# A change to a kernel

A Trainium2 kernel in raw Bass for eight cores. Each change is traced through the code before it is run; then its result is given, and at the end why.

## The inputs

From the reference program:

~~~python
kernel_name = 'mk_conv_seq_d2_conv_nchw64_r2_8c1685'
~~~

The reference program's inputs, by name, type and shape, before any split over the cores:

~~~text
x: float32 [32, 32, 32, 32]
L0_conv_pe_g: float32 [32]
L0_conv_pe_b: float32 [32]
L0_conv_norm1_g: float32 [2, 32]
L0_conv_norm1_b: float32 [2, 32]
L0_conv_qkv_w: float32 [2, 32, 96]
L0_conv_qkv_b: float32 [2, 96]
L0_conv_proj_w: float32 [2, 32, 32]
L0_conv_proj_b: float32 [2, 32]
L0_conv_rpb: float32 [2, 225, 8]
L0_conv_norm2_g: float32 [2, 32]
L0_conv_norm2_b: float32 [2, 32]
L0_conv_fc1_w: float32 [2, 32, 64]
L0_conv_fc1_b: float32 [2, 64]
L0_conv_fc2_w: float32 [2, 64, 32]
L0_conv_fc2_b: float32 [2, 32]
L1_conv_Wg: float32 [16, 32]
L1_conv_bg: float32 [16]
L1_conv_Wz: float32 [32, 16]
L1_conv_bz: float32 [32]
~~~

## The kernel

This version passes the check below. Parts that the changes do not touch are left out, as marked.

~~~python
from contextlib import ExitStack
import numpy as np
import concourse.bass as bass
from concourse import mybir
F32 = mybir.dt.float32
F32R = mybir.dt.float32r
ACT = mybir.ActivationFunctionType
ALU = mybir.AluOpType
AX_X = mybir.AxisListType.X
P = 128
CORES = 8
C, SIDE = 32, 32
QUAD = P // C
IMGS = QUAD
TOK = SIDE * SIDE
WS, SHIFT, NH = 8, 4, 8
# ... lines 17 to 24 left out
UNITS0 = (SIDE // WS) * (SIDE // (2 * WS))
# ... lines 26 to 81 left out
def beside(cols):
# ... lines 83 to 86 left out
    return np.concatenate(list(cols.values()), 1), spans
# ... lines 88 to 119 left out
def build(nc, x, consts, spans, weights, places, biases, out):
    ctx = ExitStack()
    with ctx:
# ... lines 123 to 126 left out
        ps = ctx.enter_context(nc.psum_tensor("ps", [P, 8, HALF], F32))
        xa = sb("xa", [P, TOK])
        xb = sb("xb", [P, TOK])
# ... lines 130 to 184 left out
        hn = sb("hn", [P, TOK])
# ... lines 186 to 201 left out
        p_set, p_mask, s_onehot, s_ind, s_gw, s_bq0 = [sem(n) for n in (
            "p_set", "p_mask", "s_onehot", "s_ind", "s_gw", "s_bq0")]
# ... lines 204 to 206 left out
        s_wset, s_gain, s_lvl, s_level, s_byr = [sem(n) for n in "s_wset s_gain s_lvl s_level s_byr".split()]
        (s_cen, s_al, s_sq, s_var, s_ln, s_rstd, s_norm, s_aff, s_f1, s_gelu, s_half, s_f2, s_mres) = [
            [sem(f"s_{n}{h}") for h in range(HALVES)]
            for n in "cen al sq var ln rstd norm aff f1 gelu half f2 mres".split()]
        (a_hs, a_qk, a_v, a_q32, a_k32, a_qm, a_kb, a_qx, a_vx, a_mx, a_red, a_mt, a_mxx, a_s, a_exp,
         a_pv, a_nd, a_den, a_ld, a_rden, a_ots, a_pr, a_res, a_kbd) = [sem("a_" + n) for n in (
             "hs qk v q32 k32 qm kb qx vx mx red mt mxx s exp pv nd den ld rden ots pr res kbd".split())]
        (n_hi, n_lo, n_mx, n_red, n_m8, n_mt, n_cr, n_g, n_gv, n_s, n_exp, n_pv, n_y, n_z, n_nd, n_rcp, n_tmp,
         n_res, n_zero) = [sem("n_" + n) for n in (
             "hi lo mx red m8 mt cr g gv s exp pv y z nd rcp tmp res zero".split())]
# ... lines 217 to 221 left out
        def after(eng, signal, count):
            if count > 0:
                eng.wait_ge(signal, count)
# ... lines 225 to 238 left out
        def centred(pe, n, h, src):
            for j in range(QUAD):
                at = quarter(n, h, j)
                for i in range(QUAD):
                    r = slice(C * i, C * i + C)
                    mm = nc.tensor.matmul(centres[C * j:C * j + C, i], centre[r, r], src[r, at:at + P], start=True, stop=True)
            mm.then_inc(s_cen[h], 1)
        def variances(pe, n, h):
            pe.wait_ge(s_sq[h], n + 1)
            for i in range(QUAD):
                for j in range(QUAD):
                    r = slice(C * j, C * j + C)
                    mm = nc.tensor.matmul(spreads[C * i:C * i + C, j], share[r], sq[r, h, i * P:(i + 1) * P],
                                          start=True, stop=True)
            mm.then_inc(s_var[h], 1)
# ... lines 254 to 260 left out
        def centred_pairs(pe, n, h, src):
            for c in range(2):
                for j in range(QUAD):
                    at = quarter(n, h, j)
                    for i in (2 * c, 2 * c + 1):
                        r = slice(C * i, C * i + C)
                        mm = nc.tensor.matmul(ps[C * j:C * j + C, 2 + i % 2, P * c:P * c + P], centre[r, r], src[r, at:at + P],
# ... lines 268 to 286 left out
        def logs_pairs(act, n, h):
            act.wait_ge(s_var[h], n + 1)
            nc.scalar.activation(lnv[:, h].rearrange("p (c b t) -> p c b t", c=2, b=2), two_banks(2 * P), ACT.Ln,
                                 bias=const("eps")).then_inc(s_ln[h], 1)
        def aligned(h):
            return ps[:, 2 + h, :]
        def centred_aligned(pe, h):
            nc.tensor.matmul(aligned(h), centre, half_cols(xa, h), start=True, stop=True).then_inc(s_al[h], 1)
        def keep_clock(bank, n):
            for _ in range(n):
                nc.tensor.matmul(ps[:, bank, 0:P], centre, centre, start=True, stop=True)
        def squares(act, n, h):
            act.wait_ge(s_cen[h], n + 1)
            nc.scalar.activation(sq[:, h].rearrange("p (i t) -> p i t", i=QUAD), centres, ACT.Square).then_inc(s_sq[h], 1)
        def logs(act, n, h):
            act.wait_ge(s_var[h], n + 1)
            nc.scalar.activation(lnv[:, h].rearrange("p (j t) -> p j t", j=QUAD), spreads, ACT.Ln,
                                 bias=const("eps")).then_inc(s_ln[h], 1)
        def reciprocals(act, n, h):
            act.wait_ge(s_ln[h], n + 1)
            after(act, s_norm[h], n)
            nc.scalar.activation(rs[:, h], lnv[:, h], ACT.Exp, scale=-0.5).then_inc(s_rstd[h], 1)
        def deviations(act, n, h):
            logs(act, n, h)
            reciprocals(act, n, h)
        def normalised(dve, n, h, src, dst):
            dve.wait_ge(s_rstd[h], n + 1)
            at = quarter(n, h, 0)
            count = min(HALF, TOK - at)
            for first, to, size in ((at, 0, count), (0, count, HALF - count)):
                if size:
                    o = slice(h * HALF + to, h * HALF + to + size)
                    op = nc.vector.tensor_tensor(dst[:, o], src[:, first:first + size], rs[:, h, to:to + size], ALU.mult)
            op.then_inc(s_norm[h], 1)
        def embedded(dve, h):
            dve.wait_ge(s_al[h], 1)
            dve.wait_ge(s_rstd[h], 1)
            nc.vector.scalar_tensor_tensor(half_cols(xa, h), aligned(h), v("pe_g"), rs[:, h], ALU.mult, ALU.mult)\
                .then_inc(s_norm[h], 1)
            dve.wait_ge(s_norm[h], 1)
            nc.vector.tensor_scalar(half_cols(xa, h), half_cols(xa, h), v("pe_b"), None, ALU.add).then_inc(s_aff[h], 1)
# ... lines 328 to 334 left out
        def expand(pe, blk, h):
            pe.wait_ge(s_norm[h], 2 * blk + 3)
            for i in range(QUAD):
                for f in range(2):
                    r, o = slice(C * i, C * i + C), C * ((i + f) % QUAD)
                    at = 3 * C + C * f
                    mm = nc.tensor.matmul(hidden(h, f)[o:o + C], level[r, blk, at:at + C], half_cols(hn, h)[r],
                                          start=True, stop=True)
            mm.then_inc(s_f1[h], 1)
# ... lines 344 to 347 left out
        def contract(pe, blk, h):
            pe.wait_ge(s_gelu[h], 2 * blk + 2)
            for first in range(2):
                for i in range(QUAD):
                    for part in range(2):
                        f = (first + part) % 2
                        g = C * ((i + f) % QUAD)
                        mm = nc.tensor.matmul(folded(blk, h)[C * i:C * i + C, part], v(f"r2{blk}")[g:g + C, C * f:C * f + C],
                                              ge[g:g + C, h, f, part * (HALF // 2):(part + 1) * (HALF // 2)],
                                              start=(first == 0), stop=(first == 1))
                if first == 0:
                    mm.then_inc(s_half[h], 1)
                    pe.wait_ge(s_half[h], blk + 1)
            mm.then_inc(s_f2[h], 1)
        def mlp_residual(dve, blk, h):
            dve.wait_ge(s_f2[h], blk + 1)
            if blk == 1:
                for part in range(2):
                    at = (h * HALF + part * (HALF // 2) + SHIFT * SIDE) % TOK
                    pieces = [(at, 0, min(HALF // 2, TOK - at))]
                    if at + HALF // 2 > TOK:
                        pieces.append((0, TOK - at, at + HALF // 2 - TOK))
                    for first, to, size in pieces:
                        own = xb[:, first:first + size]
                        op = nc.vector.scalar_tensor_tensor(own, folded(blk, h)[:, part, to:to + size], v("f2b1"), own, ALU.add, ALU.add)
                op.then_inc(s_mres[h], 1)
                return
            for part in range(2):
                o = slice(h * HALF + part * (HALF // 2), h * HALF + (part + 1) * (HALF // 2))
                bank, from_rows, to_rows = [t.rearrange("p (y x) -> p y x", x=SIDE) for t in (folded(blk, h)[:, part], xa[:, o], xb[:, o])]
                for x0, x1, tx in ((SHIFT, SIDE, 0), (0, SHIFT, SIDE - SHIFT)):
                    op = nc.vector.scalar_tensor_tensor(to_rows[:, :, tx:tx + x1 - x0], bank[:, :, x0:x1], v("f2b0"),
                                                        from_rows[:, :, x0:x1], ALU.add, ALU.add)
            op.then_inc(s_mres[h], 1)
# ... lines 382 to 394 left out
        def last_of_block(u):
            return u % UNITS0 == UNITS0 - 1
# ... lines 397 to 399 left out
            return ps[:, bank, at:at + P].rearrange("p (w n) -> p w n", w=2)
        def masked_kind(u):
            if u < UNITS0:
                return None
            it, k = divmod(u % UNITS0, 2)
            return (1, 2)[k] if it == SIDE // WS - 1 else (None, 0)[k]
        def bias_query_loads(u):
            return 16 * ((0, 0) if u < UNITS0 else (2, 4) if u < 2 * UNITS0 - 2 else (4, 8))[u % 2]
        def pairs(tile, b, a):
# ... lines 409 to 415 stand in the diff
            def values(u, b, keyed):
                pe.wait_ge(a_hs, u + 1)
                pe.wait_ge(a_k32, keyed)
# ... lines 419 to 426 stand in the diff
                pe.wait_ge(a_hs, u + 1)
                after(pe, a_k32, u)
                after(pe, a_qx, u)
                after(pe, a_vx, u if u <= u0 + 1 or u == late_tokens else u - 1)
                after(pe, a_res, u - 3 if u == end - 1 else u - 4)
                nc.tensor.matmul(ps[:, 0, 0:P], wq[:, blk].rearrange("p i c -> p (i c)"), hs[:, u % 3, :], start=True, stop=True)
                nc.tensor.matmul(ps[:, 0, 2 * P:3 * P], wk[:, blk].rearrange("p i c -> p (i c)"), hs[:, u % 3, :],
                                 start=True, stop=True).then_inc(a_qk, 1)
            def max_scores(u, b, at):
                t = TILES[at]
                if at == 0:
                    pe.wait_ge(a_qm, u + 1)
                    pe.wait_ge(a_kb, 2 * u + 1)
                    after(pe, s_biask[b], bias_query_loads(u))
                if at == 0 and u < 2:
                    pe.wait_ge(s_bk0[b], 32)
                if at == 2:
                    pe.wait_ge(a_kb, 2 * u + 2)
                    if u == u0:
                        pe.wait_ge(a_kbd, blk + 1)
                after(pe, a_red, 4 * u + at - 1)
                nc.tensor.matmul(ps[:, 2 + at % 2, :], qm[:, b, t].rearrange("p j n -> p (j n)"),
                                 kbx[:, b, t].rearrange("p h m -> p (h m)"), start=True, stop=True).then_inc(a_mx, 1)
            def exp_scores(u, b, within):
                pe.wait_ge(a_k32, u + 1)
                pe.wait_ge(a_qx, u + 1)
                after(pe, a_exp, 4 * u)
# ... lines 454 to 474 left out
            def sums(u, b):
                pe.wait_ge(a_exp, 4 * u + 4)
# ... lines 477 to 481 left out
                        for g in range(4):
                            h = 2 * g + e
                            mm = nc.tensor.matmul(po[32 * g:32 * g + 32, WTOK * i:WTOK * i + WTOK], vx[:, b, i, h, :],
                                                  ex[:, b, i, WTOK * h:WTOK * h + WTOK], start=(e == 0), stop=(e == 1))
                mm.then_inc(a_pv, 1)
            def denominators(u, b):
                pe.wait_ge(a_nd, u + 1)
                nc.tensor.matmul(pdn, const("shift"), nd[:, b].rearrange("p i n -> p (i n)"),
                                 start=True, stop=True).then_inc(a_den, 1)
            def project(u, b, valued):
                pe.wait_ge(a_ots, u + 1)
                pe.wait_ge(a_vx, valued)
                if not last_of_block(u):
                    after(pe, a_res, u)
                for w in range(2):
                    for i in range(IMGS):
                        mm = nc.tensor.matmul(ppr(u)[C * i:C * i + C, w, :], wp[:, blk, w, :], ots[:, b, i, :],
                                              start=True, stop=True)
                mm.then_inc(a_pr, 1)
            def first_half_norm(part):
                if part == 0:
                    pe.wait_ge(a_res, u0 + n // 2)
                    pe.wait_ge(a_mxx, end - 1)
# ... lines 505 to 510 stand in the diff
                    centred_pairs(pe, 3, 1, xb)
                else:
# ... lines 513 to 518 stand in the diff
            ahead(1)
            max_scores(u0, 0, 2)
            max_scores(u0, 0, 3)
            queries_keys(u0 + 1, 1)
            ahead(2)
            for u in range(u0, end):
                b = u % 2
                late = u >= end - 3
# ... lines 527 to 532 stand in the diff
                    exp_scores(u, b, lambda part: None)
                if late:
                    pe.wait_ge(a_qx, min(u + 2, end))
                    project(u - 2, b, u + 1)
# ... lines 537 to 543 stand in the diff
                    pe.wait_ge(s_ln[0], mlp + 1)
                if waiting:
# ... lines 546 to 559 stand in the diff
                sums(u, b)
                if waiting:
                    queries_keys(u + 2, b)
                if u - 2 >= u0 and not late:
                    project(u - 2, b, min(u + 2, end))
# ... lines 565 to 582 stand in the diff
            def queries(u, b):
                act.wait_ge(a_qk, u + 1)
                after(act, a_qm, u - 1)
                after(act, a_qx, u - 1)
                nc.scalar.activation(q32[:, b], pq, ACT.Identity, bias=fold(blk, 0)).then_inc(a_q32, 1)
            def keys(u, b):
                after(act, a_s, 4 * u - 4)
                after(act, a_kb, 2 * u - 2)
                if u == u0 + 2:
                    act.wait_ge(a_kbd, blk + 1)
                nc.scalar.activation(k32[:, b], pk, ACT.Identity, bias=fold(blk, 1)).then_inc(a_k32, 1)
# ... lines 594 to 601 left out
            def exps(u, b, i):
                after(act, a_pv, u - 1)
                act.wait_ge(a_s, 4 * u + i + 1)
                nc.scalar.activation(ex[:, b, i, :], ps[:, EXP_BANKS[i], :], ACT.Exp).then_inc(a_exp, 1)
            def values(u, b):
                act.wait_ge(a_v, u + 1)
                after(act, a_pv, u - 1)
                if u == u0:
                    act.wait_ge(a_qx, u + 1)
                for w in range(2):
                    r = slice(64 * w, 64 * w + 64)
                    for e in range(2):
                        at = 8 * e + HD * w
                        op = nc.scalar.activation(
                            vx[r, b].rearrange("p i (g e) c -> p i g e c", e=2)[:, :, :, e, at:at + HD],
                            pvv[r, :, :, e], ACT.Copy)
                op.then_inc(a_vx, 1)
            def sums_copy(u, b):
# ... lines 620 to 629 stand in the diff
                    .then_inc(a_rden, 1)
            queries(u0, 0)
            keys(u0, 0)
            max_queries(u0, 0)
            ahead(0)
            values(u0, 0)
            ahead(1)
            queries(u0 + 1, 1)
            keys(u0 + 1, 1)
            max_queries(u0 + 1, 1)
# ... lines 640 to 642 left out
            for u in range(u0, end):
                b = u % 2
                waiting = blk == 1 and u == u0
                if u == end - 2:
                    squares_pairs(act, mlp, 0)
                if waiting:
                    squares_pairs(act, 3, 1)
                for i in range(IMGS):
                    if i == 2 and u == end - 2:
                        logs_pairs(act, mlp, 0)
                    if i == 2 and waiting:
                        logs_pairs(act, 3, 1)
                    exps(u, b, i)
                if u == end - 2:
# ... lines 657 to 672 stand in the diff
                    max_queries(u + 2, b)
                if u == end - 2:
                    for f in range(2):
# ... lines 676 to 686 stand in the diff
            end = u0 + n
            def first_keys(u):
                dve.wait_ge(a_k32, u + 1)
                after(dve, a_mx, 4 * u)
                r = slice(64, P)
                for w in range(2):
                    op = nc.vector.scalar_tensor_tensor(
                        pairs(kbx, 0, 1)[r, w], pk[r, w].unsqueeze(1).broadcast_to([64, NH, WTOK]), fold(blk, 1)[r],
                        head8[r].unsqueeze(2).broadcast_to([64, NH, WTOK]), ALU.add, ALU.mult)
                op.then_inc(a_kbd, 1)
            def spread(u, b):
                dve.wait_ge(a_k32, u + 1)
# ... lines 699 to 722 left out
            def residual(u):
                it, b = divmod(u - u0, 2)
                dve.wait_ge(a_pr, u + 1)
                for w in range(2):
                    window = ppr(u)[:, w, :].rearrange("p (r s) -> p r s", s=WS)
                    for r, count, y in strip(blk, it):
                        at = rows[:, y:y + count, 16 * b + 8 * w:16 * b + 8 * w + 8]
                        op = nc.vector.scalar_tensor_tensor(at, window[:, r:r + count], fold(blk, 3), at,
                                                            ALU.add, ALU.add)
                op.then_inc(a_res, 1)
            first_keys(u0)
            spread(u0, 0)
            ahead(0)
            for at in range(4):
                maxima(u0, 0, at)
            max_spread(u0, 0)
            ahead(1)
            for u in range(u0, end):
                b = u % 2
                if u0 <= u - 3 and u < end - 2:
# ... lines 743 to 748 stand in the diff
                    for at in range(4):
                        if u == end - 2 and at == 3:
                            normalised(dve, mlp, 0, tokens, hn)
                        maxima(u + 1, 1 - b, at)
                        if u == u0 and at == 0:
                            ahead(2)
# ... lines 755 to 771 stand in the diff
            def stage(u, it, keyed):
                pool.wait_ge(s_norm[half_of(blk, u)], norm + 1)
                pool.wait_ge(a_kb, keyed)
                after(pool, a_qk, u - 2)
                after(pool, a_v, u - 2)
                x = 16 * (u % 2)
                for w in range(2):
                    window = hs[:, u % 3, 64 * w:64 * w + 64].rearrange("p (r s) -> p r s", s=WS)
                    for r, count, y in strip(blk, it):
                        op = nc.gpsimd.tensor_copy(window[:, r:r + count],
                                                   rows[:, y:y + count, x + 8 * w:x + 8 * w + 8])
                op.then_inc(a_hs, 1)
            def spread(u, b, staged):
                pool.wait_ge(a_k32, u + 1)
                after(pool, a_mx, 4 * u - 4)
                pool.wait_ge(a_hs, staged)
                after(pool, a_ots, u - 3)
                for a in range(1 if u == u0 else 2):
                    r = slice(64 * a, 64 * a + 64)
                    nc.gpsimd.tensor_tensor(
                        pairs(kbx, b, a)[r], k32[r, b].unsqueeze(2).broadcast_to([64, 2, NH, WTOK]),
                        head8[r].unsqueeze(1).unsqueeze(3).broadcast_to([64, 2, NH, WTOK]), ALU.mult)\
                        .then_inc(a_kb, 2 if u == u0 else 1)
            def normalise(u, b, spreads):
                pool.wait_ge(a_kb, 2 * spreads)
                pool.wait_ge(a_rden, u + 1)
                pool.wait_ge(a_nd, u + 1)
                nc.gpsimd.tensor_tensor(ots[:, b], nd[:, b], rden[:, b], ALU.mult).then_inc(a_ots, 1)
# ... lines 800 to 808 left out
            def unit(i, k, inside):
# ... lines 810 to 818 left out
                else:
                    pool.wait_ge(a_kb, keyed)
                between(u - u0)
# ... lines 822 to 864 left out
        def weights_pool(pool, blk):
            own = img4.unsqueeze(2).broadcast_to([P, QUAD, C])
            pool.wait_ge(s_level, blk + 1)
            for n, w in enumerate((wq, wk, wv)):
                op = nc.gpsimd.tensor_tensor(w[:, blk], level[:, blk, C * n:C * n + C].unsqueeze(1).broadcast_to([P, QUAD, C]),
                                             own, ALU.mult)
            op.then_inc(s_wset, 1)
# ... lines 872 to 911 left out
        def bias_high(act, blk):
            act.wait_ge(s_byk[blk], 32)
            nc.scalar.activation(bst[:, blk], byk[:, blk], ACT.Copy).then_inc(s_byhi, 1)
        def bias_low(dve, blk):
            dve.wait_ge(s_byhi, blk + 1)
            nc.vector.tensor_tensor(bst[64:P, blk], byk[64:P, blk], bst[64:P, blk].bitcast(F32), ALU.subtract).then_inc(s_bst, 1)
# ... lines 918 to 933 left out
        def value_weights(pool):
            pool_settle(pool, nc.gpsimd.tensor_tensor(wg1[:], v("wg"), const("gone"), ALU.add))
            pool_settle(pool, nc.gpsimd.tensor_copy(wghi[:], wg1[:]))
            pool_settle(pool, nc.gpsimd.tensor_tensor(wglo[:], wg1[:], wghi[:].bitcast(F32), ALU.subtract))
            gp = const("gpart")
            nc.gpsimd.tensor_scalar(wgt[:], wghi[:].bitcast(F32), gp[:, 0:1], 0.0, ALU.mult, ALU.add)
            pool_settle(pool, nc.gpsimd.tensor_scalar(wgu[:], wglo[:].bitcast(F32), gp[:, 1:2], 0.0, ALU.mult, ALU.add))
            nc.gpsimd.tensor_tensor(gw[:], wgt[:], wgu[:], ALU.add).then_inc(s_gw, 1)
        def split(dve, h):
            dve.wait_ge(s_mres[h], 2)
            for first, count, to in turned(h):
                at = h * HALF + to
                op = nc.vector.tensor_copy(hi4[:, at:at + count], xb[:, first:first + count])
            op.then_inc(n_hi, 1)
            dve.wait_ge(n_hi, h + 1)
            for first, count, to in turned(h):
                at = h * HALF + to
                op = nc.vector.tensor_tensor(lo4[:, at:at + count], xb[:, first:first + count],
                                             hi4[:, at:at + count].bitcast(F32), ALU.subtract)
            op.then_inc(n_lo, 1)
        BLOCKS = TOK // P
        PARTS = HALVES * IMGS
        LEAD = 16
        SCORES = BLOCKS * PARTS
        QUEUED = BLOCKS // 2
        ROWS_AT, VALUES_AT = 10, 12
        SUMS_LAG, COPY_AT, FINISH_AT = 3, 11, 14
        STEPS = SCORES + LEAD + FINISH_AT + 4
        py = ps[:, 6, :]
# ... lines 963 to 965 left out
        AHEAD = QUEUED
# ... lines 967 to 969 left out
        def one_of(step, every, count):
            i, rest = divmod(step, every)
# ... lines 972 to 975 left out
        def first_operands(copy, h, which, signal):
            at = slice(h * HALF, (h + 1) * HALF)
            for dst, n, part in which:
                op = copy(dst[C * n:C * n + C, 0, at], part[0:C, at].bitcast(F32))
            op.then_inc(signal, 1)
        def nl_tensor(pe):
            def max_scores(m):
                i, s = divmod(m, 2 * BLOCKS)
                if s == 0:
                    pe.wait_ge(n_ops[i], OPERANDS)
                if m in (AHEAD, BLOCKS):
                    for signal in n_first:
                        pe.wait_ge(signal, 1 + m // BLOCKS)
                after(pe, n_red, m - 2)
                scores(ps[:, m % 3, :], lop[0:P - 1], rop[0:P - 1], i, *block_and_half(m)).then_inc(n_mx, 1)
            def max_scores_ahead(m):
                max_scores(m)
# ... lines 993 to 998 left out
            def values(i):
                pe.wait_ge(n_cr, 2 * i + 1)
                for m in range(BLOCKS):
                    mm = nc.tensor.matmul(pg[:, m, :], lop[:, i, m * P:(m + 1) * P], gw[:], start=True, stop=True)
                mm.then_inc(n_g, 1)
            def exp_scores(e):
                u, nb = divmod(e, BLOCKS)
                if nb == 0:
                    pe.wait_ge(n_c[u], 16)
                after(pe, n_exp, e - 2)
                scores(ps[:, 3 + e % 3, :], lop, rop, u // 2, nb, u % 2).then_inc(n_s, 1)
# ... lines 1010 to 1030 left out
            def rest():
                for step in range(STEPS):
                    e = step - LEAD
                    if AHEAD <= step < SCORES:
                        max_scores(step)
                    if AHEAD <= step < LEAD:
                        keep_clock(3, 1)
                    if 0 <= e < SCORES:
                        exp_scores(e)
                    if (q := one_of(e - SUMS_LAG - QUEUED + 1, QUEUED, 2 * PARTS)) is not None:
                        sums(q // 2, q % 2)
                    if (u := one_of(step - ROWS_AT, BLOCKS, PARTS)) is not None:
                        max_rows(u)
                    if (i := one_of(step - VALUES_AT, 2 * BLOCKS, IMGS)) is not None:
                        values(i)
                    if (u := one_of(e - FINISH_AT, BLOCKS, PARTS)) is not None:
                        finish(u)
            return max_scores_ahead, rest
# ... lines 1049 to 1055 left out
        def nl_vector(dve):
# ... lines 1057 to 1069 left out
            def invert_sums(u, part):
                at = part * P // 2
                if part == 0:
                    dve.wait_ge(n_nd, u + 1)
                    after(dve, n_tmp, u - 1)
                nc.vector.reciprocal(rcp[:, u % 2, at:at + P // 2], nd2[:, u % 2, P + at:P + at + P // 2])\
                    .then_inc(n_rcp, 1)
# ... lines 1077 to 1079 left out
                nc.vector.reciprocal(rcp[:, u % 2, :], pden).then_inc(n_rcp, 1)
                dve.wait_ge(n_rcp, 2 * u + 1)
                dve.wait_ge(n_res, u)
                nc.vector.tensor_tensor(tmp[:, u % 2, :], pnum, rcp[:, u % 2, :], ALU.mult).then_inc(n_tmp, 1)
                dve.wait_ge(n_tmp, u + 1)
                dve.wait_ge(n_xq[u], 16 * QUAD)
                dve.wait_ge(n_out[u % 2], 16 * QUAD * (u // 2))
                add_tokens(nc.vector, u).then_inc(n_res, 1)
            def rest():
                split(dve, 1)
# ... lines 1090 to 1096 stand in the diff
                        if (u := one_of(step - LEAD - FINISH_AT - 1 - 2 * part, BLOCKS, PARTS - 1)) is not None:
                            invert_sums(u, part)
                finish_last(PARTS - 1)
            return maxima, rest
        def nl_scalar(act):
            def shift_rows(u):
                act.wait_ge(n_mt, u + 1)
                nc.scalar.activation(cr[:, u % 2, :], pm, ACT.Copy).then_inc(n_cr, 1)
            def copy_values(i):
                act.wait_ge(n_g, i + 1)
# ... lines 1107 to 1117 left out
            for part in ((rop, 0, hi4), (rop, 1, hi4)), ((lop, 0, hi4),):
                first_operands(lambda out, at: nc.scalar.activation(out, at, ACT.Copy), 1, part, n_first[1])
            for step in range(STEPS):
                e = step - LEAD
# ... lines 1122 to 1125 left out
                if (u := one_of(step - ROWS_AT, BLOCKS, PARTS)) is not None:
                    shift_rows(u)
                if (i := one_of(step - VALUES_AT, 2 * BLOCKS, IMGS)) is not None:
# ... lines 1129 to 1148 left out
        def nl_sync(sp):
            def operands(i, at=slice(0, TOK)):
                r = slice(C * i, C * i + C)
                for dst, parts in ((lop, (hi4, lo4, hi4)), (rop, (hi4, hi4, lo4))):
                    for n, part in enumerate(parts):
                        sp.dma_start(dst[C * n:C * n + C, i, at].bitcast(F32), part[r, at].bitcast(F32)).then_inc(n_ops[i], 16)
# ... lines 1155 to 1159 left out
            def beside(u):
                i = u // 2
                for q in range(QUAD):
                    y = image_rows(u, q)
                    sp.dma_start(xq[C * q:C * q + C, u, :], xb[C * i:C * i + C, y * SIDE:y * SIDE + P]).then_inc(n_xq[u], 16)
# ... lines 1165 to 1188 left out
        TOTAL = 2 * UNITS0
# ... lines 1190 to 1194 left out
        def _(sp):
# ... lines 1196 to 1210 left out
            sp.wait_ge(a_mx, 4 * UNITS0)
# ... lines 1212 to 1221 left out
            for n in range(2):
                sp.wait_ge(n_out[n], 16 * QUAD * PARTS // 2)
        @block.gpsimd
        def _(pool):
            pool_settle(pool, attention_zeros(pool))
            pool.wait_ge(s_const, CONST_LOADED)
            pool.wait_ge(s_wts, 16)
            for blk in range(2):
                gains(pool, blk)
            bias_by_query(pool)
# ... lines 1232 to 1237 stand in the diff
                pool.wait_ge(s_late, 16)
                pool.wait_ge(a_kb, 2 * UNITS0)
                pool.wait_ge(a_hs, UNITS0)
                pool.wait_ge(a_ots, u - 1)
                for n, kind in enumerate(((PLAIN, RIGHT), (BELOW, BOTH))[u - (UNITS0 - 2)]):
# ... lines 1243 to 1254 stand in the diff
                    pool.wait_ge(a_kb, 2 * min(UNITS0 + u + 3, 2 * UNITS0))
                    pool.wait_ge(a_hs, min(UNITS0 + u + 4, 2 * UNITS0))
                    pool.wait_ge(a_ots, UNITS0 + max(u - 1, 0))
                    nc.gpsimd.memset(tile[0][3 * C:P, i].bitcast(F32), tile[1]).then_inc(n_zero, 1)
                    pool.wait_ge(n_zero, u + 1)
            att_pool(pool, UNITS0, UNITS0, xa, 3, rows_beside)
            nl_pool(pool)
        @block.tensor
        def _(pe):
            pe.wait_ge(s_const, CONST_LOADED)
            keep_clock(1, 2)
            pe.wait_ge(s_x[0], 16)
            centred(pe, 0, 0, xa)
            keep_clock(1, 1)
            variances(pe, 0, 0)
            centred_aligned(pe, 0)
            pe.wait_ge(s_x[1], 16)
            pe.wait_ge(s_ln[0], 1)
            centred(pe, 0, 1, xa)
# ... lines 1274 to 1276 left out
            centred(pe, 1, 0, xa)
            pe.wait_ge(s_rest, 16)
            fold_tensor(0)
            variances(pe, 1, 0)
            fold_tensor(1)
            pe.wait_ge(s_ln[0], 2)
            variances(pe, 0, 1)
# ... lines 1284 to 1286 left out
            pe.wait_ge(s_wset, 1)
            def first_scores(step):
                if step == 0:
                    pe.wait_ge(s_aff[1], 1)
                    pe.wait_ge(s_ln[1], 1)
                    centred(pe, 1, 1, xa)
                    for blk in range(2):
                        fold_values(pe, blk)
                    keep_clock(2, 2)
                    pe.wait_ge(s_onehot, 1)
                elif step == 1:
                    variances(pe, 1, 1)
                else:
# ... lines 1300 to 1310 stand in the diff
                    keep_clock(1, 4)
                elif step == 1:
                    pe.wait_ge(s_ln[1], 3)
                    expand(pe, 0, 1)
                else:
                    keep_clock(1, 3)
# ... lines 1317 to 1338 stand in the diff
            x_q = x.rearrange("i c h w -> (i c) (h w)")
            for h in range(HALVES):
                act.dma_start(half_cols(xa, h), x_q[:, h * HALF:(h + 1) * HALF]).then_inc(s_x[h], 16)
            for r in range(2):
                act.dma_start(byq[64 * r:64 * r + 64, 0], biases[0, 0]).then_inc(s_bq0, 16)
            table(EXP_AND_LN)
            act.wait_ge(s_const, CONST_LOADED)
            squares(act, 0, 0)
            deviations(act, 0, 0)
            squares(act, 0, 1)
            level_copies(act)
            squares(act, 1, 0)
            deviations(act, 1, 0)
            deviations(act, 0, 1)
            act.wait_ge(s_rest, 16)
            bias_high(act, 0)
            nc.scalar.activation(ind[:], const("ind").rearrange("p (t n) -> p t n", t=4), ACT.Copy).then_inc(s_ind, 1)
            act.wait_ge(s_fold, 1)
            act.wait_ge(s_onehot, 1)
            def first_constants(step):
                if step == 0:
                    squares(act, 1, 1)
# ... lines 1361 to 1372 stand in the diff
                    for f in range(2):
                        gelu(act, 0, 1, f)
                    table(EXP_AND_LN)
            att_scalar(act, UNITS0, UNITS0, 4, second_half)
            squares(act, 4, 1)
            deviations(act, 4, 1)
            table(GELU)
            for f in range(2):
                gelu(act, 1, 1, f)
            table(EXP_AND_LN)
            for h in range(HALVES):
                act.wait_ge(s_mres[h], 2)
            nl_scalar(act)
        @block.vector
        def _(dve):
# ... lines 1388 to 1391 left out
            for blk in range(2):
                fold_vector(dve, blk)
            normalised(dve, 1, 0, xa, xb)
            embedded(dve, 1)
            bias_low(dve, 0)
            def first_folds(step):
                if step == 1:
                    for blk in range(2):
                        fold_last(dve, blk)
# ... lines 1401 to 1420 stand in the diff
    import concourse.bacc as bacc
    from concourse.bass_utils import run_bass_kernel_spmd
    nc = bacc.Bacc("TRN2", target_bir_lowering=False, num_devices=CORES)
    consts, spans = shape_constants()
    repeated = {}
    def give(name, a):
        a = np.ascontiguousarray(a)
        repeated[name] = a
        return nc.dram_tensor(name, a.shape, mybir.dt.from_np(a.dtype), kind="ExternalInput").ap()
# ... lines 1430 to 1441 left out
~~~

## The check

Each version is built for the chip and then run in the instruction-level simulator with its race detector on. The run must end, and the outputs must be finite and agree with the reference within bounds. A version can fail by a data race, a semaphore race, a deadlock, NaN or inf, wrong values, a read of memory that it has not written, or a refusal by the build. The simulator fills memory that was never written with NaN and refuses most reads of bytes that still belong to an earlier tile.

## Change 1, to the kernel above

~~~diff
--- before.py
+++ after.py
@@ -409,7 +409,7 @@
             return tile[:, b].rearrange("p (w a) x n -> p w a x n", a=2)[:, :, a]
         def half_of(blk, u):
             return (u % UNITS0 // 2) // 2 if blk == 0 else min(u % UNITS0 // 2, 1)
-        def att_tensor(pe, u0, n, mlp, ahead, src):
+        def att_tensor(pe, u0, n, mlp, between, ahead, src):
             blk = u0 // n
             end = u0 + n
             late_tokens = u0 + 2 if blk == 1 else None
@@ -419,8 +419,7 @@
                 after(pe, a_vx, u)
                 if u > u0:
                     pe.wait_ge(a_qx, u + 1)
-                if u == end - 1:
-                    pe.wait_ge(a_res, u - 2)
+                    after(pe, a_res, u - 2 if u >= end - 2 else u - 3)
                 nc.tensor.matmul(ps[:, 0, P:2 * P], hs[:, u % 3, :], wv[:, blk].rearrange("p i c -> p (i c)"),
                                  start=True, stop=True).then_inc(a_v, 1)
             def queries_keys(u, b):
@@ -505,6 +504,9 @@
                     centred_pairs(pe, mlp, 0, src)
                 else:
                     variances_pairs(pe, mlp, 0)
+            def first_half_contract(part):
+                if part == 1:
+                    contract(pe, blk, 0)
             def second_half_norm(part):
                 if part == 0:
                     pe.wait_ge(s_mres[1], 1)
@@ -513,6 +515,7 @@
                     variances_pairs(pe, 3, 1)
             values(u0, 0, u0)
             queries_keys(u0, 0)
+            between()
             ahead(0)
             max_scores(u0, 0, 0)
             max_scores(u0, 0, 1)
@@ -527,6 +530,8 @@
                 waiting = late_tokens is not None and u == u0
                 if u == end - 2:
                     exp_scores(u, b, first_half_norm)
+                elif u == end - 1:
+                    exp_scores(u, b, first_half_contract)
                 elif waiting:
                     exp_scores(u, b, second_half_norm)
                 else:
@@ -537,7 +542,9 @@
                 if u == end - 1:
                     denominators(u - 1, 1 - b)
                     if blk == 0:
-                        contract(pe, blk, 0)
+                        pe.wait_ge(a_exp, 4 * end)
+                        pe.wait_ge(s_mres[0], 1)
+                        centred(pe, 3, 0, xb)
                     sums(u, b)
                     break
                 if u == end - 2:
@@ -546,14 +553,14 @@
                     pe.wait_ge(s_ln[1], 4)
                 max_scores(u + 1, 1 - b, 0)
                 max_scores(u + 1, 1 - b, 1)
+                values(u + 1, 1 - b, u + 2)
                 if u + 2 < end and not waiting:
                     queries_keys(u + 2, b)
-                max_scores(u + 1, 1 - b, 2)
                 if u == 1:
                     pe.wait_ge(s_late, 16)
                 if u > u0:
                     denominators(u - 1, 1 - b)
-                values(u + 1, 1 - b, u + 2 if waiting else min(u + 3, end))
+                max_scores(u + 1, 1 - b, 2)
                 max_scores(u + 1, 1 - b, 3)
                 if blk == 0 and u == u0:
                     pe.wait_ge(s_fold, FOLDED)
@@ -565,18 +572,11 @@
                 if u == end - 2:
                     pe.wait_ge(a_red, 4 * end)
                     expand(pe, blk, 0)
-            project(end - 2, 0, end)
-            if blk == 0:
-                pe.wait_ge(s_mres[0], 1)
-                centred(pe, 3, 0, xb)
-            denominators(end - 1, 1)
             if blk == 0:
                 variances(pe, 3, 0)
-            else:
-                contract(pe, blk, 0)
-            project(end - 1, 1, end)
-            if blk == 0:
-                keep_clock(3, 2)
+            project(end - 2, 0, end)
+            denominators(end - 1, 1)
+            return lambda: project(end - 1, 1, end)
         def att_scalar(act, u0, n, mlp, ahead):
             blk = u0 // n
             end = u0 + n
@@ -620,10 +620,11 @@
                 act.wait_ge(a_pv, u + 1)
                 after(act, a_ots, u - 1)
                 nc.scalar.activation(nd[:, b].rearrange("p i n -> p (i n)"), po, ACT.Copy).then_inc(a_nd, 1)
-            def invert_sums(u, b):
+            def sums_logs(u, b):
                 act.wait_ge(a_den, u + 1)
                 after(act, a_rden, u)
                 nc.scalar.activation(lden[:], pdn, ACT.Ln).then_inc(a_ld, 1)
+            def invert_sums(u, b):
                 act.wait_ge(a_ld, u + 1)
                 after(act, a_ots, u - 1)
                 nc.scalar.activation(rden[:, b].rearrange("p i n -> p (i n)"), lden[:], ACT.Exp, scale=-1.0)\
@@ -657,16 +658,20 @@
                     reciprocals(act, mlp, 0)
                 if waiting:
                     reciprocals(act, 3, 1)
+                if u > u0:
+                    sums_logs(u - 1, 1 - b)
+                if u + 1 < end:
+                    values(u + 1, 1 - b)
                 if u + 2 < end and not waiting:
                     staged(u + 2, b)
                 if u > u0:
                     invert_sums(u - 1, 1 - b)
-                if u + 1 < end:
-                    values(u + 1, 1 - b)
                 if u + 2 < end and not waiting:
                     max_queries(u + 2, b)
                 if u == end - 2:
                     table(GELU)
+                if blk == 0 and u == end - 1:
+                    squares(act, 3, 0)
                 sums_copy(u, b)
                 if waiting:
                     staged(u + 2, b)
@@ -676,11 +681,11 @@
                         gelu(act, blk, 0, f)
                     table(EXP_AND_LN)
             if blk == 0:
-                bias_high(act, 1)
-                squares(act, 3, 0)
+                deviations(act, 3, 0)
+            sums_logs(end - 1, 1)
             invert_sums(end - 1, 1)
             if blk == 0:
-                deviations(act, 3, 0)
+                bias_high(act, 1)
         def att_vector(dve, u0, n, tokens, mlp, ahead):
             rows = tokens[:].rearrange("p (y x) -> p y x", x=SIDE)
             blk = u0 // n
@@ -743,6 +748,10 @@
                     residual(u - 3)
                 if u + 1 < end:
                     spread(u + 1, 1 - b)
+                if u == end - 1:
+                    mlp_residual(dve, blk, 0)
+                    if blk == 1:
+                        split(dve, 0)
                 if u >= end - 3:
                     residual(u - 2)
                 if u + 1 < end:
@@ -755,17 +764,14 @@
                     max_spread(u + 1, 1 - b)
                 if u == u0:
                     ahead(3)
+            residual(end - 2)
             if blk == 0:
-                mlp_residual(dve, blk, 0)
-            residual(end - 2)
+                normalised(dve, 3, 0, xb, xa)
             dve.wait_ge(a_rden, end)
             dve.wait_ge(a_nd, end)
             dve.wait_ge(a_ots, end - 1)
             nc.vector.tensor_tensor(ots[:, 1], nd[:, 1], rden[:, 1], ALU.mult).then_inc(a_ots, 1)
             residual(end - 1)
-            if blk == 1:
-                mlp_residual(dve, blk, 0)
-                split(dve, 0)
         def att_pool(pool, u0, n, normed, norm, between):
             rows = normed[:].rearrange("p (y x) -> p y x", x=SIDE)
             blk = u0 // n
@@ -1090,7 +1096,7 @@
                 dve.wait_ge(n_lo, 2)
                 for part in ((rop, 2, lo4),), ((lop, 1, lo4), (lop, 2, hi4)):
                     first_operands(nc.vector.tensor_copy, 1, part, n_first[0])
-                for step in range(AHEAD - 1, STEPS):
+                for step in range(AHEAD, STEPS):
                     if step < SCORES:
                         maxima(step)
                     for part in range(2):
@@ -1232,6 +1238,10 @@
             pool.wait_ge(s_rest, 16)
             weights_pool(pool, 0)
             def between(u):
+                if u == 3:
+                    pool.wait_ge(a_kb, 2 * (u + 3))
+                    weights_pool(pool, 1)
+                    pool.wait_ge(s_wset, 2)
                 if u < UNITS0 - 2:
                     return
                 pool.wait_ge(s_bm, 32)
@@ -1243,12 +1253,9 @@
                     bias_masked(kind).then_inc(p_mask, 1)
                     pool.wait_ge(p_mask, 2 * (u - (UNITS0 - 2)) + n + 1)
                 if u == UNITS0 - 1:
-                    weights_pool(pool, 1)
-                    pool.wait_ge(s_wset, 2)
+                    value_weights(pool)
+                    pool.wait_ge(s_gw, 1)
             att_pool(pool, 0, UNITS0, xb, 1, between)
-            pool.wait_ge(a_ots, UNITS0)
-            value_weights(pool)
-            pool.wait_ge(s_gw, 1)
             def rows_beside(u):
                 tile, i = ((lop, 1.0), (rop, 0.0))[u % 2], u // 2
                 if i < IMGS:
@@ -1300,11 +1307,14 @@
                     pe.wait_ge(s_ind, 1)
                     pe.wait_ge(s_bst, 1)
                     pe.wait_ge(s_ln[1], 2)
-            att_tensor(pe, 0, UNITS0, 2, first_scores, xa)
-            pe.wait_ge(a_res, UNITS0)
-            pe.wait_ge(s_ln[0], 4)
-            centred(pe, 2, 1, xa)
+            last_projection = att_tensor(pe, 0, UNITS0, 2, lambda: None, first_scores, xa)
             pe.wait_ge(s_wset, 2)
+            def first_end():
+                last_projection()
+                keep_clock(3, 2)
+                pe.wait_ge(a_res, UNITS0)
+                pe.wait_ge(s_ln[0], 4)
+                centred(pe, 2, 1, xa)
             def second_half(step):
                 if step == 0:
                     variances(pe, 2, 1)
@@ -1317,22 +1327,24 @@
                     pe.wait_ge(a_mxx, UNITS0 + 1)
                     contract(pe, 0, 1)
                     pe.wait_ge(s_bst, 2)
-            att_tensor(pe, UNITS0, UNITS0, 4, second_half, xb)
+            last_projection = att_tensor(pe, UNITS0, UNITS0, 4, first_end, second_half, xb)
+            last_projection()
             pe.wait_ge(a_res, 2 * UNITS0)
             centred(pe, 4, 1, xb)
-            keep_clock(0, 1)
-            variances(pe, 4, 1)
-            keep_clock(0, 3)
-            pe.wait_ge(s_ln[1], 5)
-            expand(pe, 1, 1)
             pe.wait_ge(n_zero, 2 * IMGS)
             pe.wait_ge(s_gw, 1)
             max_scores_ahead, rest = nl_tensor(pe)
-            for m in range(AHEAD - 1):
-                max_scores_ahead(m)
+            max_scores_ahead(0)
+            max_scores_ahead(1)
+            variances(pe, 4, 1)
+            max_scores_ahead(2)
+            max_scores_ahead(3)
+            keep_clock(3, 2)
+            pe.wait_ge(s_ln[1], 5)
+            expand(pe, 1, 1)
+            keep_clock(3, 3)
             contract(pe, 1, 1)
-            max_scores_ahead(AHEAD - 1)
-            keep_clock(3, 10)
+            keep_clock(3, 7)
             rest()
         @block.scalar
         def _(act):
@@ -1361,12 +1373,12 @@
                 else:
                     deviations(act, 1, 1)
             att_scalar(act, 0, UNITS0, 2, first_constants)
-            squares(act, 2, 1)
             act.wait_ge(s_late, 16)
             nc.scalar.activation(cls[:], const("cls"), ACT.Copy)
             nc.scalar.activation(off[:], const("off").rearrange("p (t n) -> p t n", t=3), ACT.Copy)
             def second_half(step):
                 if step == 0:
+                    squares(act, 2, 1)
                     deviations(act, 2, 1)
                 else:
                     table(GELU)
@@ -1401,20 +1413,20 @@
                 elif step == 3:
                     normalised(dve, 1, 1, xa, xb)
             att_vector(dve, 0, UNITS0, xa, 2, first_folds)
-            normalised(dve, 3, 0, xb, xa)
-            bias_low(dve, 1)
             def second_half(step):
                 if step == 0:
                     normalised(dve, 2, 1, xa, hn)
                 elif step == 1:
+                    bias_low(dve, 1)
                     mlp_residual(dve, 0, 1)
                 elif step == 2:
                     normalised(dve, 3, 1, xb, xa)
             att_vector(dve, UNITS0, UNITS0, xb, 4, second_half)
-            normalised(dve, 4, 1, xb, hn)
             maxima_ahead, rest = nl_vector(dve)
             for m in range(AHEAD - 1):
                 maxima_ahead(m)
+            normalised(dve, 4, 1, xb, hn)
+            maxima_ahead(AHEAD - 1)
             mlp_residual(dve, 1, 1)
             rest()
 def kernel(**inputs):
~~~

### Trace

1. The hunks, in order.
 - `att_tensor` gains `between`.
 - `values` on PE replaces the last-unit `a_res` wait with `u - 2 if u >= end - 2 else u - 3`. Bank 0, columns P:2P.
 - `first_half_contract` is added and runs inside `exp_scores(end - 1)`. Folded banks, `s_half`, `s_f2`.
 - `between()` runs after the first `queries_keys`.
 - At `end - 1`, `centred(3, 0)` moves ahead of `sums`, with waits on `a_exp` and `s_mres[0]`.
 - In the PE loop, `values(u + 1)` moves ahead of `queries_keys(u + 2)`, and `max_scores` 2 moves later.
 - The PE tail is reordered and the last projection is returned as a lambda.
 - ACT: `sums_logs` is split off, `values` moves ahead of `staged`, and `squares(3, 0)` and `bias_high(1)` move.
 - DVE: `mlp_residual`, `split(0)` and `normalised(3, 0)` move.
 - The non-local `maxima` range now starts at AHEAD.
 - Pool: `weights_pool(1)` moves to `u == 3` within `between`, and `value_weights` moves into `between`.
 - PE, ACT and DVE glue follows the new order, as does the non-local start.

2. `values` and `a_res`. Projections write `ppr(u)`, whose bank is in left-out lines. With eight units, trip u=3 runs `values(4)` with `a_res >= 1`; the last earlier projection is `project(0)`, issued in trip 2. Trip 4 runs `values(5)` with `a_res >= 2` after `project(1)`. Trip 5 issues `project(3)` first, and `values(6)` waits for 4. Trip 6 issues `project(4)`, and `values(7)` waits for 5. Every projection issued earlier has been consumed, so this count closes it.

3. Does `values(u + 1)` in its new place collide with readers of the query and key columns of bank 0? It waits for `a_k32 >= u + 2` and `a_qx >= u + 2`, which cover unit u+1. Unit u+2 has not been written yet. That closes.

4. Next is `queries_keys(u + 2)`, now behind `values(u + 1)`. Both write bank 0: `ps[:, 0, P:2 * P]` for values, `ps[:, 0, 0:P]` and `ps[:, 0, 2 * P:3 * P]` for queries and keys. ACT reads the value result in `values`, from `pvv`, after `act.wait_ge(a_v, u + 1)`, and then raises `a_vx`. Is that read finished before PE writes the bank again? The only wait on it is `after(pe, a_vx, u if u <= u0 + 1 or u == late_tokens else u - 1)`.

5. By hand for block 0. In the prologue, `values(0)` is followed by `queries_keys(0)`, then `queries_keys(1)` waits for `a_vx >= 1`, which covers unit 0. In trip u=0 the order is `values(1)`, then `queries_keys(2)`. The argument is 2, above u0+1=1, and `late_tokens` is None, so the wait is `a_vx >= 1`. Unit 1's copy raises `a_vx` to 2, and it is not waited for. In trip u=2, `values(3)` is followed by `queries_keys(4)` with `a_vx >= 3`, while unit 3's copy gives 4. In trip u=5, `values(6)` is followed by `queries_keys(7)` with `a_vx >= 6`, where 7 would be needed. The old order put `queries_keys(u + 2)` before `values(u + 1)`, so the latest outstanding value tile was unit u, and `u - 1` of the argument covered it exactly. The `late_tokens` case, where values came first, used the full `u`.

6. Does another wait order it? `queries_keys(4)` in trip 2 also waits for:
 - `a_hs >= 5`: Pool's `stage(4)` waits on `s_norm`, `a_kb`, `a_qk` and `a_v >= 2`. None needs ACT's `values(3)`.
 - `a_k32 >= 4`: `keys(3)` was issued by ACT in trip 1, before `values(3)` in trip 2.
 - `a_qx >= 4`: this is the expanded query of unit 3. Its producer is in left-out lines, but its inputs are queries, not `vx`, and `values(3)` itself had already waited for it on PE.
 - `a_res` of 0 adds nothing.
 The preceding `max_scores(3, 0)` and `(3, 1)` wait on `a_red`, which leads to the maxima of DVE. In the other direction, ACT's `values(3)` waits for `a_v >= 4`, `a_pv >= 2` and nothing on `a_qk`. ACT's `queries(4)`, which does wait for `a_qk`, now comes after `values(3)`. The two accesses are therefore unordered in both directions.

7. Does it matter when the columns differ? The Trainium skill on PSUM says that two engines on one bank and quadrant collide even at disjoint columns, and that semaphores should guard by bank. The matmuls write all 128 partitions, and ACT reads `pvv[r, ...]` on 64-partition halves, so quadrants coincide. The exact definition of `pvv` is left out, but the values matmul fixes its bank as 0.

8. Liveness around the moved blocks. PE at u=7 needs `s_mres[0] >= 1` from DVE, whose `mlp_residual` needs the contraction issued inside `exp_scores(7)`. That waits for the gelus ACT ran at the end of trip 6, before `exps(7)`. ACT's `squares(3, 0)` needs `s_cen[0] >= 4`, raised before `sums(7)`; ACT reaches it after `sums_logs(6)`, whose denominators were issued before `centred`. No cycle shows.

9. Block boundary. `values(8)` needs `a_hs >= 9`; Pool's `stage(8)` needs `s_norm[0] >= 4`. DVE raises that in `normalised(3, 0)` after `residual(6)`, and neither needs `project(7)`. `project(7)` follows in `first_end`, and `residual(7)` then gives `a_res >= 8`. `weights_pool(1)` runs at u=3 and writes only `[:, 1]`, and PE waits for `s_wset >= 2`. This order also completes.

10. Other moves. `centred(3, 0)` no longer follows `residual(5)` through `s_mres`, since `mlp_residual` now precedes it on DVE. Whether `ppr(5)` shares the bank of `centres` is in left-out lines. `variances(3, 0)` now precedes `project(6)`; the old order left the residual of unit 6 unordered with variances, so those banks were already separate. For the non-local part, `maxima_ahead(AHEAD - 1)` takes over the step removed from `range`. Scores 0 to 3 are all issued before the contraction, so counts match.

11. Weighing. The bank-0 conflict of steps 4 to 7 arises first in trip 0 of block 0 and repeats in most trips. No printed wait closes it. No deadlock or refusal appears ahead of it. The expected first failure is a PSUM conflict between PE's `queries_keys(u + 2)` and ACT's copy of the values of unit u+1. The residual doubt is whether a wait in the left-out lines orders them.

Verdict before the run: it fails with a data race (chance of passing: 12 in 100).

### Result

The version failed with a data race.

~~~text
PsumBankConflict: PSUM bank conflict (core 0): Activation READ(ps) and the earlier PE WRITE(ps) both use PSUM bank 0, partitions 0-31, and nothing orders them: the earlier instruction is PE instruction #217 and engine Activation is only synchronized with PE instructions through #215.
Prior Instruction I-866 :  PE Matmult out=[dt.float32@ps_set+256:[[4096, 128], [1, 128]]] in=[dt.float32@hs_set+256:[[384, 128], [1, 128]], dt.float32@wk_set:[[256, 128], [1, 128]]] start_tensor_calc=True stop_tensor_calc=True tile_size=(128, 128) tile_position=(0, 0)  update:S[a_qk]++1
Current Instruction I-3275 : ACT Activation wait:S[a_v]>=2 out=[dt.float32@vx_set+1024:[[2048, 64], [64, 16], [1, 4]]] in=[dt.float32@ps_set+128:[[4096, 64], [8, 16], [1, 4]], 0, 1, 0] func=ActivationFunctionType.Copy 
~~~

## Trying a fix

Steps 4 to 6 found this: PE #217 is the key matmul of `queries_keys(2)`; ACT waiting for `a_v>=2` copies unit 1's values. ACT's copy must follow `a_qk`. Moving ACT's `values` before `staged` also stopped `a_vx` covering key reads before `project`; `a_k32` must.

~~~diff
--- before.py
+++ after.py
@@ -539,4 +539,5 @@
                 if late:
                     pe.wait_ge(a_qx, min(u + 2, end))
+                    pe.wait_ge(a_k32, min(u + 2, end))
                     project(u - 2, b, u + 1)
                 if u == end - 1:
@@ -569,4 +570,5 @@
                     queries_keys(u + 2, b)
                 if u - 2 >= u0 and not late:
+                    pe.wait_ge(a_k32, u + 3)
                     project(u - 2, b, min(u + 2, end))
                 if u == end - 2:
@@ -662,4 +664,6 @@
                     sums_logs(u - 1, 1 - b)
                 if u + 1 < end:
+                    if u + 2 < end and not waiting:
+                        act.wait_ge(a_qk, u + 3)
                     values(u + 1, 1 - b)
                 if u + 2 < end and not waiting:
~~~

ACT reads values only after the next query and key writes, which need no `a_vx` from that copy. A PE wait on `a_vx >= u + 2` instead would deadlock, since `sums_logs` needs a later `denominators`. The `a_k32` counts name keys already issued, so they should complete. The main risk is another bank conflict in the moved tail, norm or non-local blocks, whose banks are partly left out. Chance of passing: 72 in 100.

The patched version passed the check.

The run confirms the ordering, on no chip. The patch cures trip 0. From trip 1 `sums_logs` already orders the copy and the added `a_qk` wait is redundant, so "Steps 4 to 6 found this" is wrong for step 6. "Must follow `a_qk`" is too strong: in trip 0 alone PE could wait for `a_vx >= 2`, and there that wait would not deadlock. The `project` part guesses its bank; the late `a_k32` wait repeats what `a_ots` gives. No run isolates either.

## Why change 1 failed

The rule is in the PSUM page of the Trainium skill: two engines on one bank and quadrant collide even at disjoint columns. Before the change, ACT ran `staged(u + 2, b)`, which waits for `a_qk`, ahead of the value copy, and PE issued the queries and keys first.

For `project` in trips that are not late, the old ACT order also let `a_vx` imply that the keys of unit u+2 had been read. That matters if `ppr` lies in bank 0, which is likely from the `a_res` waits.

A chip would be exposed too: the skill gives an error status and wrong data for such overlap (not run).

The trace in hindsight. Steps 4, 5 and 7 decided it, reaching the reported pair in trip 0. Step 6 is false for its example. In trip 2 ACT runs `sums_logs(1)` before `values(3)`, and `sums_logs(1)` waits for `a_den >= 2`. PE raises that count in `denominators(1)`, which it issues after `queries_keys(4)`. The copy of unit 3 is therefore ordered after those matmuls, and the two accesses are not "unordered in both directions". The same chain holds in every later trip that issues `queries_keys(u + 2)` in the new place, so step 11 is false where it says that the conflict "repeats in most trips". Step 5 is false where it says that in trip 5 a count of 7 "would be needed": the same chain orders that copy, and a wait for 7 there would deadlock.

Only trip 0 of block 0 lacks it, because `sums_logs` and `denominators` are skipped at `u == u0`; in block 1 that trip is `waiting` and keeps `queries_keys(u + 2)` after `sums`. Step 6 leaned on left-out lines for the producer of `a_qx`; the message settles that nothing there ordered the copy in trip 0. Step 7's doubt about `pvv` is settled by offset 128 in `ps`.

The trace did not ask what else `a_vx` had implied on ACT. The patched version differs only by added waits and ran to its end, which supports the liveness found in steps 8 and 9.

To carry over. When two matmul groups that share a PSUM bank swap places on PE, or another engine's read of that bank moves within its queue, recount each count-based wait for the tile now outstanding, and check the order of the other engine's reads of the whole bank against both groups.
